# A change to a kernel

A Trainium2 kernel in raw Bass. Each change is traced through the code before it is run; then its result is given, and at the end why.

## The inputs

From the reference program:

~~~python
kernel_name = 'mk_xattn_ffn_d2_seqx_r8_0b6d4f'
~~~

The reference program's inputs, by name, type and shape:

~~~text
x: float32 [8, 128, 128]
ctx_1024: float32 [8, 128, 128]
fside_Bx16xSxS2_0: float32 [8, 16, 128, 128]
fside_SxS2_0: float32 [128, 128]
mask_BxS2_bf0: bool [8, 128]
L0_xattn_Wq: float32 [128, 128]
L0_xattn_bq: float32 [128]
L0_xattn_Wk: float32 [128, 128]
L0_xattn_bk: float32 [128]
L0_xattn_Wv: float32 [128, 128]
L0_xattn_bv: float32 [128]
L0_xattn_Wo: float32 [128, 128]
L0_xattn_bo: float32 [128]
L0_ffn_Wg: float32 [128, 8]
L0_ffn_W1: float32 [8, 128, 256]
L0_ffn_W2: float32 [8, 256, 128]
L1_xattn_Wq: float32 [128, 128]
L1_xattn_bq: float32 [128]
L1_xattn_Wk: float32 [128, 128]
L1_xattn_bk: float32 [128]
L1_xattn_Wv: float32 [128, 128]
L1_xattn_bv: float32 [128]
L1_xattn_Wo: float32 [128, 128]
L1_xattn_bo: float32 [128]
L1_ffn_ew: float32 [6, 3]
L1_ffn_act_w: float32 [6]
L1_ffn_We: float32 [20, 128, 128]
L1_ffn_be: float32 [20, 128]
L1_ffn_Wq: float32 [6, 128, 128]
L1_ffn_Wk: float32 [6, 128, 128]
L1_ffn_Wv: float32 [6, 128, 128]
L1_ffn_Wo: float32 [6, 128, 128]
L1_ffn_ln_g: float32 [128]
L1_ffn_ln_b: float32 [128]
~~~

## The kernel

This version passes the check below. Parts that the changes do not touch are left out, as marked.

~~~python
from contextlib import ExitStack
import concourse.bass as bass
from concourse import mybir
F32 = mybir.dt.float32
U8 = mybir.dt.uint8
U32 = mybir.dt.uint32
ALU = mybir.AluOpType
ACT = mybir.ActivationFunctionType
AX_X = mybir.AxisListType.X
NB = 8
T = 128
E = 128
H0, D0 = 16, 8
G1, H1 = 8, 8
NEXP, HID = 8, 256
H3, D3 = 8, 16
NODES = 6
SCALE0 = D0 ** -0.5
SCALE1 = 2 ** -0.5
# ... lines 20 to 22 left out
class Batch:
    def __init__(self, reg, off):
        self.reg, self.off = reg, off
        self.n = off if reg is None else 2 * reg + off
        self.p = off % 2
        self.turn = off // 2 if reg is None else reg + off // 2
    def before(self, k):
        off = self.off - k
        if self.reg is None and not 0 <= off < NB:
            return None
        return Batch(self.reg, off)
def over_batches(eng, step, lag, second=None, last=None, first=0):
    ahead = 4 if lag > 2 else 2
    for t in range(first, ahead):
        if t == 1 and second:
            second()
        step(Batch(None, t))
    with eng.Fori(0, (NB - ahead) // 2) as i:
        for off in (ahead, ahead + 1):
            step(Batch(i, off))
    for t in range(NB, NB + lag):
        if t == NB + lag - 1 and last:
            last()
        step(Batch(None, t))
def node_sources(c):
    nsrc = min(c + 1, 5)
    first = sum(min(k + 1, 5) for k in range(c))
    snode = c - nsrc
    return (c, snode + 1, snode + nsrc // 2 + 1), (first + nsrc - 1, first, first + nsrc // 2)
def xattn_ffn_kernel(nc, x_h, ctxT_h, fside_h, mask_h, wa_h, wb_h, wc_h, wd_h, cols_h, rows_h, out_h):
    ctx = ExitStack()
    with ctx:
        def sb(name, shape, dt=F32):
            return ctx.enter_context(nc.sbuf_tensor(name, shape, dt))
        def sem(name):
            return ctx.enter_context(nc.semaphore(name))
        x_all = sb("x_all", [T, NB, E])
# ... lines 60 to 64 left out
        wc = sb("wc", [E, 4, 128])
# ... lines 66 to 69 left out
        w1 = wb[:, NEXP:NEXP + NEXP * HID].rearrange("p (k m) -> p k m", m=128)
# ... lines 71 to 75 left out
        bv_row, bo_row, bqkv1_row, bo1_row, g_row, b_row = (
            rows[:, 0, :], rows[:, 1, :], rows[:, 2:5, :], rows[:, 5, :], rows[:, 6, :], rows[:, 7, :])
        ident = sb("ident", [128, 128])
# ... lines 79 to 81 left out
        minus_half = sb("minus_half", [128, NB])
        iota8 = sb("iota8", [128, NEXP])
        half_am = sb("half_am", [T, T])
        pad_all = sb("pad_all", [T, NB, T])
        nodesT = sb("nodesT", [E, NODES + 1, NB, T])
# ... lines 87 to 90 left out
        def part(tile2, start, *shape):
            size = 1
            for n in shape:
                size *= n
            names = "abcd"[:len(shape)]
# ... lines 96 to 107 stand in the diff
        rstd_a = sb("rstd_a", [T, NB])
        xn_a, xnT_a = nodesT[:, 1, :, :], nodesT[:, 2, :, :]
        kT_all = nodesT[:, 3, :, :]
        qT_all, v_all = nodesT[:, 4, :, :], nodesT[:, 5, :, :]
# ... lines 112 to 124 left out
        xbo = sb("xbo", [T, 2, E])
        gsm = sb("gsm", [T, 2, 8, NEXP])
        gidx = sb("gidx", [T, 2, 8], U32)
        gcol = sb("gcol", [T, 2, 8])
        comb = sb("comb", [T, 2, NEXP])
        relu_h = part(flat_c, 0, 2, 4, T)
        h2 = part(flat_b, 0, 2, 16, T)
        kv_all = sb("kv_all", [T, NB, 2, E])
        q1 = sb("q1", [T, 2, E])
        pr0 = part(flat_a, 0, 2, 512)
        pr1 = part(flat_a, 1024, 2, 512)
        sc1 = part(flat_a, 2048, 2, 512)
        m1 = sb("m1", [T, 2, 64])
        e1 = part(flat_a, 3072, 2, 512)
        l1 = sb("l1", [T, 2, 64])
        rl1 = sb("rl1", [T, 2, 64])
        ev = part(flat_c, 1024, 2, G1, E)
        ctx1 = sb("ctx1", [T, 2, E])
        ctx1T = sb("ctx1T", [E, 2, T])
# ... lines 144 to 156 left out
        ps = ctx.enter_context(nc.psum_tensor("ps", [128, 8, 512], F32))
# ... lines 158 to 222 left out
        def _(pool):
# ... lines 224 to 246 left out
            def attn0(t):
                if (b := t.before(0)) is not None:
                    pool.wait_ge(s["a_k"], 2)
                    pool.wait_ge(s["a_s_ps"], 4 * b.n + 4)
                    pool.tensor_tensor(km[:, b.p, 8:16, :],
                                       kT_all[:, b.n, :].unsqueeze(1).to_broadcast([E, 8, T]),
                                       head0[:, 8:16].unsqueeze(2).to_broadcast([E, 8, T]),
                                       ALU.mult).then_inc(s["a_km_pool"], 1)
                if (b := t.before(2)) is not None:
                    pool.wait_ge(s["a_x"], b.n + 1)
                    pool.wait_ge(ld["rows"], 16)
                    pool.tensor_tensor(xbo[:, b.p, :], x_all[:, b.n, :], bo_row, ALU.add).then_inc(s["a_xbo"], 1)
                if (b := t.before(0)) is not None:
                    pool.wait_ge(s["a_bias"], 2 * b.n + 2)
                    pool.tensor_tensor(am[:, b.p, :], half_am[:, :], pad_all[:, b.n, :],
                                       ALU.add).then_inc(s["a_am"], 1)
                    pool.wait_ge(s["a_am"], b.n + 1)
                    for half in range(2):
                        pool.wait_ge(fs_landed[b.p][half], 16 * (b.turn + 1))
                        heads = fs[:, b.p, 8 * half:8 * half + 8, :]
                        pool.tensor_tensor(heads, heads, am[:, b.p, :].unsqueeze(1).to_broadcast([T, 8, T]),
                                           ALU.add).then_inc(s["a_bias"], 1)
            pool.sem_inc(s["a_bias"], 4)
# ... lines 270 to 283 stand in the diff
                    pool.tensor_tensor(
                        ev[:, b.p, :, :].rearrange("p s (l h e) -> p l h s e", h=H1, e=2)[:, :, :, :, 1],
                        e1[:, b.p, :].rearrange("p (l h s) -> p l h s", h=H1, s=G1),
# ... lines 287 to 294 stand in the diff
                    kv = kv_all[:, b.n, 0, :].rearrange("p (s h e) -> p h s e", h=H1, e=2)[:, :, :, 1]
                    pool.tensor_tensor(
# ... lines 297 to 308 stand in the diff
                if (i := at(0)) is not None:
                    c, b = ITEMS[i]
                    pool.wait_ge(s["d_qqk"], i + 1)
                    if i >= 3:
                        pool.wait_ge(s["d_s_ps"], 2 * (i - 2))
                    pool.tensor_tensor(km3[:, i % 3, :, :],
                                       qqk[:, b, 2, :].unsqueeze(1).to_broadcast([E, H3, T]),
                                       head3[:, :].unsqueeze(2).to_broadcast([E, H3, T]),
                                       ALU.mult).then_inc(s["d_km"], 1)
                if (b := to_finish(at, 7)) is not None:
                    pool.tensor_tensor(xb[:, b, :], x_all[:, b, :], b_row, ALU.add).then_inc(s["e_xb"], 1)
                    pool.wait_ge(s["e_veps"], b + 1)
                    pool.tensor_tensor(rstd_a[:, b:b + 1], veps_a[:, b:b + 1], minus_half[:, 0:1],
# ... lines 322 to 324 left out
        def _(pe):
# ... lines 326 to 331 left out
            for b in range(NB):
                last = pe.matmul(ps[:, 6 + b // 4, 128 * (b % 4):128 * (b % 4) + 128], ctxT[:, b, :], wa[:, 2, :],
# ... lines 334 to 350 left out
            def attn0(t):
                front, back, done = t.before(1), t.before(2), t.before(3)
                def scores(b, k):
# ... lines 354 to 361 left out
                def turn(b, k):
                    pe.wait_ge(s["a_exp"], 4 * b.n + k + 1)
                    pe.wait_ge(s["a_pT_dve" if k % 2 == 0 else "a_pT_act"], 2 * b.n + k // 2 + 2)
                    for h in range(4):
                        last = pe.transpose(ps[:, 4 + k % 2, 128 * h:128 * h + 128], prob[:, b.p, 4 * k + h, :],
# ... lines 367 to 371 left out
                if done is not None:
# ... lines 373 to 377 left out
                    for u in range(4):
                        for j in range(4):
                            last = pe.matmul(ps[32 * j:32 * j + 32, 7, 0:128],
# ... lines 381 to 400 left out
            def keys_values1():
                pe.wait_ge(ld["wc"], 16)
                pe.wait_ge(s["a_nmax"], 4 * NB + 4)
                for b in range(NB):
                    last = pe.matmul(ps[:, b // 2, 256 * (b % 2):256 * (b % 2) + 256], ctxT[:, b, :],
# ... lines 406 to 412 left out
            def fold_weights():
# ... lines 414 to 418 left out
                for c in range(NODES):
# ... lines 420 to 425 left out
                    pe.matmul(ps[:, bank, 384:512], beT[:, c, 2:3].to_broadcast([E, 128]), wd[:, 6, c, :],
                              start=True, stop=True).then_inc(s["f_w_ps"], 1)
                pe.wait_ge(s["f_w"], NODES)
                for c in range(NODES):
                    pe.matmul(ps[:, 7, 2 * c:2 * c + 1], wd[:, 4, c, :], beT[:, c, 0:1], start=True, stop=True)
# ... lines 431 to 438 stand in the diff
                        pe.wait_ge(s["b_y"], 8 * b.n + 4 + e)
                    for k in (2 * e, 2 * e + 1):
                        last = pe.matmul(ps[:, 4 + e // 4, 128 * (e % 4):128 * (e % 4) + 128], h2[:, b.p, k, :],
                                         w2[:, k, :], start=(k % 2 == 0), stop=(k % 2 == 1))
# ... lines 443 to 480 stand in the diff
                    for g in range(G1):
# ... lines 482 to 518 stand in the diff
                def turn(i, k):
                    pe.wait_ge(s["d_exp"], 8 * i + 4 * k + 4)
                    if i >= 1:
                        pe.wait_ge(s["d_pT_act" if k else "d_pT_dve"], i)
                    for h in range(4):
                        last = pe.transpose(ps[:, 4 + k, 128 * h:128 * h + 128], p3[:, i % 2, 4 * k + h, :],
                                            ident[:, :])
                    last.then_inc(s["d_pT_ps"], 1)
# ... lines 527 to 529 left out
                if (i := at(0)) is not None:
# ... lines 531 to 534 left out
                    else:
                        pe.wait_ge(s["n_xnT"], b + 1)
                    if i >= 1:
                        pe.wait_ge(s["d_v"], i)
                    pe.matmul(ps[:, 6, 0:128], wres[:, c, :], nodesT[:, sq, b, :], start=True, stop=True)
# ... lines 540 to 550 left out
                def scores(i, k):
# ... lines 552 to 573 left out
                if back is not None:
# ... lines 575 to 582 left out
                    for u in range(2):
                        for j in range(4):
                            last = pe.matmul(ps[32 * j:32 * j + 32, 7, 0:128],
# ... lines 586 to 590 left out
        def _(act):
# ... lines 592 to 596 left out
            for n in range(2):
                act.wait_ge(s["a_proj_ps"], n + 1)
                act.activation(kT_all[:, 4 * n:4 * n + 4, :], ps[:, 4 + n, :], ACT.Identity, bias=bk_half[:, 0:1],
                               scale=0.5 * SCALE0).then_inc(s["a_k"], 1)
            for n in range(2):
                act.wait_ge(s["a_xnT_ps"], 4 * n + 4)
                act.activation(xnT_a[:, 4 * n:4 * n + 4, :], ps[:, n, :], ACT.Copy).then_inc(s["a_xnT"], 1)
# ... lines 604 to 606 left out
            act.sem_inc(s["a_pT_act"], 2)
            act.sem_inc(s["a_r"], 1)
            def attn0(t):
                front, back = t.before(1), t.before(2)
                def turned(b, k):
                    act.wait_ge(s["a_pT_ps"], 4 * b.n + k + 5)
                    act.wait_ge(s["a_pv_ps"], b.n + 1)
                    act.activation(probT[:, 4 * k:4 * k + 4, :], ps[:, 5, :], ACT.Copy).then_inc(s["a_pT_act"], 1)
                def exps(b, k):
                    act.wait_ge(s["a_nmax"], 4 * b.n + k + 5)
                    for h in range(4 * k, 4 * k + 4):
                        last = act.activation(prob[:, b.p, h, :], fs[:, b.p, h, :], ACT.Exp, scale=-1.0,
                                              bias=nmax[:, b.p, h:h + 1], accum_out=den[:, b.p, h:h + 1])
                    last.then_inc(s["a_exp"], 1)
                if front is not None:
                    if front.reg is not None or front.off >= 1:
# ... lines 623 to 632 stand in the diff
                    act.wait_ge(s["a_r_ps"], back.n + 1)
                    act.activation(r_bc[:, back.p, :], ps[:, 6, 0:128], ACT.Copy).then_inc(s["a_r"], 1)
# ... lines 635 to 669 stand in the diff
                    if i >= 2:
                        act.wait_ge(s["d_pT_ps"], 2 * i - 3 + k)
                        act.wait_ge(s["d_rden"], i - 1)
                    for h in range(4):
                        act.activation(p3[:, i % 2, 4 * k + h, :],
                                       ps[:, 2 * (i % 2) + k, 128 * h:128 * h + 128], ACT.Exp,
# ... lines 676 to 679 left out
                if (i := at(4)) is not None:
# ... lines 681 to 683 left out
                    act.activation(p3T[:, 4:8, :], ps[:, 5, :], ACT.Copy).then_inc(s["d_pT_act"], 1)
                if (b := to_norm(at, 1)) is not None:
                    act.wait_ge(s["n_xnT_ps"], b + 1)
# ... lines 687 to 699 left out
        def _(dve):
# ... lines 701 to 703 left out
                dve.memset(tile[:, :, :], 0.0).then_inc(s["v_zeroed"], 1)
# ... lines 705 to 728 left out
            def attn0(t):
                front, back, done = t.before(1), t.before(2), t.before(3)
                def turned(b, k):
                    dve.wait_ge(s["a_pT_ps"], 4 * b.n + k + 5)
                    dve.wait_ge(s["a_pv_ps"], b.n + 1)
                    dve.tensor_copy(probT[:, 4 * k:4 * k + 4, :].rearrange("p h t -> p (h t)"),
                                    ps[:, 4, :]).then_inc(s["a_pT_dve"], 1)
                def neg_scores(b, k):
                    dve.wait_ge(s["a_s_ps"], 4 * b.n + k + 9)
                    if k % 2 == 0:
                        dve.wait_ge(s["a_bias"], 2 * b.n + k // 2 + 5)
                    dve.sem_inc(s["passed"], 1)
                    for h in range(4 * k, 4 * k + 4):
                        last = dve.tensor_tensor_reduce(
                            fs[:, b.p, h, :], ps[:, k, 128 * (h % 4):128 * (h % 4) + 128], fs[:, b.p, h, :],
                            -2.0, 3.0e38, ALU.add, ALU.min, nmax[:, b.p, h:h + 1])
                    last.then_inc(s["a_nmax"], 1)
                if front is not None:
                    neg_scores(front, 0)
                    neg_scores(front, 1)
                if done is not None:
                    dve.wait_ge(s["a_pv_ps"], done.n + 2)
                    dve.wait_ge(s["a_r"], done.n + 2)
                    dve.tensor_tensor(ctxn[:, done.p, :], ps[:, 7, 0:128], r_bc[:, done.p, :],
                                      ALU.mult).then_inc(s["a_ctxn"], 1)
                if back is not None:
                    dve.wait_ge(s["a_exp"], 4 * back.n + 4)
                    dve.reciprocal(rden[:, back.p, :], den[:, back.p, :]).then_inc(s["a_rden"], 1)
                    turned(back, 0)
                    dve.wait_ge(s["a_rden"], back.n + 2)
                    dve.tensor_copy(rrow[:, back.p, :].rearrange("p (h d) -> p h d", d=D0),
                                    rden[:, back.p, :].unsqueeze(2).to_broadcast([T, H0, D0])).then_inc(s["a_rrow"], 1)
                if done is not None:
                    dve.wait_ge(s["a_o_ps"], done.n + 1)
                    dve.wait_ge(s["a_xbo"], done.n + 1)
                    dve.tensor_tensor(x_all[:, done.n, :], ps[:, 7, 128:256], xbo[:, done.p, :],
                                      ALU.add).then_inc(s["a_x"], 1)
                if front is not None:
                    b = front
                    if b.reg is not None or b.off >= 1:
# ... lines 769 to 774 stand in the diff
                    dve.tensor_copy(qT[:, b.p, :], qT_all[:, b.n, :]).then_inc(s["a_qT"], 1)
                    dve.wait_ge(s["a_k"], 2)
                    dve.tensor_tensor(km[:, b.p, 0:8, :],
# ... lines 778 to 785 stand in the diff
                    neg_scores(front, 3)
            def keys_values1():
                for n in range(4):
                    dve.wait_ge(s["kv_ps"], n + 1)
                    dve.tensor_tensor(kv_all[:, 2 * n:2 * n + 2, :, :],
                                      ps[:, n, :].rearrange("p (b k e) -> p b k e", k=2, e=E),
                                      bqkv1_row[:, 1:3, :].unsqueeze(1).to_broadcast([T, 2, 2, E]),
                                      ALU.add).then_inc(s["kv"], 1)
            over_batches(dve, attn0, 3, last=keys_values1)
            def fold_weights():
                for k, e, f in ((0, 0, 1.0), (1, 1, SCALE3), (2, 2, 1.0), (3, 2, 1.0)):
                    dve.tensor_scalar(scl[:, :, k], ew[:, :, e], f, None, ALU.mult).then_inc(s["f_scl"], 1)
                dve.wait_ge(s["f_scl"], 4)
                dve.wait_ge(ld["wd"], 16)
                for c in range(NODES):
                    dve.wait_ge(s["f_w_ps"], c + 1)
                    dve.tensor_tensor(wf[:, c, :, :], ps[:, FOLD_BANKS[c % 3], :].rearrange("p (k e) -> p k e", e=128),
                                      scl[:, c, :].unsqueeze(2).to_broadcast([E, 4, 128]),
                                      ALU.mult).then_inc(s["f_w"], 1)
                dve.wait_ge(s["f_b_ps"], 1)
                dve.tensor_tensor(bias3[:, :, 1:3], ps[:, 7, 0:2 * NODES].rearrange("p (c k) -> p c k", k=2),
                                  scl[:, :, 0:2], ALU.mult).then_inc(s["f_bias"], 1)
                dve.tensor_tensor(wres[:, :, :], wd[:, 7, :, :], ew[:, :, 0:1].to_broadcast([E, NODES, 128]),
# ... lines 809 to 829 stand in the diff
                    dve.wait_ge(s["b_y"], 8 * b.n + e + 8)
# ... lines 831 to 975 stand in the diff
                    ln_step("n", Batch(None, b))
            def norm3_apply(b):
                if b >= 2:
                    dve.wait_ge(s["n_xnT_ps"], b - 1)
                ln_apply("n", Batch(None, b))
            def norm3_start():
                for b in range(2):
# ... lines 983 to 990 stand in the diff
                back = at(4)
                if back is not None:
                    dve.wait_ge(s["d_exp"], 8 * back + 8)
                    dve.reciprocal(rden3[:, back % 2, :], den3[:, back % 2, :]).then_inc(s["d_rden"], 1)
# ... lines 995 to 997 left out
                    dve.tensor_copy(rrow[:, back % 2, :].rearrange("p (h d) -> p h d", d=D3),
                                    rden3[:, back % 2, :].unsqueeze(2).to_broadcast([T, H3, D3])).then_inc(s["d_rrow"], 1)
                if (i := at(5)) is not None:
                    c, b = ITEMS[i]
                    dve.wait_ge(s["d_o_ps"], i + 1)
                    dve.scalar_tensor_tensor(out=nodesT[:, c + 1, b, :], in0=ps[:, 7, 256:384],
                                             scalar=act_w[:, c:c + 1], in1=qqk[:, b, 0, :],
                                             op0=ALU.mult, op1=ALU.add).then_inc(s["d_node"], 1)
# ... lines 1006 to 1093 left out
~~~

## The check

Each version is built for the chip and then run in the instruction-level simulator with its race detector on. The run must end, and the outputs must be finite and agree with the reference within bounds. A version can fail by a data race, a semaphore race, a deadlock, NaN or inf, wrong values, a read of memory that it has not written, or a refusal by the build. The simulator fills memory that was never written with NaN and refuses most reads of bytes that still belong to an earlier tile.

## Change 1, to the kernel above

~~~diff
--- before.py
+++ after.py
@@ -96,12 +96,17 @@
             return tile2[:, start:start + size].rearrange(
                 "p (%s) -> p %s" % (" ".join(names), " ".join(names)), **dict(zip(names, shape)))
         flat_a, flat_b, flat_c = (t.rearrange("p a b -> p (a b)") for t in (big_a[:, :, :], big_b[:, :, :], big_c[:, :, :]))
-        stats = sb("stats", [T, 2, 6])
-        mv = sb("mv", [T, 2, 2])
-        veps = sb("veps", [T, 2])
-        rstd = sb("rstd", [T, 2])
-        xn = sb("xn", [T, 2, E])
+        stats, mv, veps, rstd, xn = {}, {}, {}, {}, {}
+        for norm in "bc":
+            stats[norm] = sb("stats_" + norm, [T, 2, 6])
+            mv[norm] = sb("mv_" + norm, [T, 2, 2])
+            veps[norm] = sb("veps_" + norm, [T, 2])
+            rstd[norm] = sb("rstd_" + norm, [T, 2])
+            xn[norm] = sb("xn_" + norm, [T, 2, E])
+        for tiles in (stats, mv, veps, rstd, xn):
+            tiles["n"] = tiles["c"]
         xnT = sb("xnT", [E, 2, T])
+        xn1T = sb("xn1T", [E, 2, T])
         stats_a = sb("stats_a", [T, NB, 6])
         mv_a = sb("mv_a", [T, NB, 2])
         veps_a = sb("veps_a", [T, NB])
@@ -270,14 +275,16 @@
             over_batches(pool, attn0, 2)
             def rstd_of(name, b):
                 pool.wait_ge(s[name + "_veps"], b.n + 1)
-                pool.tensor_tensor(rstd[:, b.p:b.p + 1], veps[:, b.p:b.p + 1], minus_half[:, 0:1],
+                pool.tensor_tensor(rstd[name][:, b.p:b.p + 1], veps[name][:, b.p:b.p + 1], minus_half[:, 0:1],
                                    ALU.pow).then_inc(s[name + "_rstd"], 1)
-            def moe(t):
-                if (b := t.before(0)) is not None:
-                    rstd_of("b", b)
-            over_batches(pool, moe, 0)
-            def attn1(t):
-                if (b := t.before(2)) is not None:
+            def moe_attn1(t):
+                cur, cur1, back1 = t.before(0), t.before(3), t.before(4)
+                if cur1 is not None:
+                    rstd_of("c", cur1)
+                if cur is not None:
+                    rstd_of("b", cur)
+                if back1 is not None:
+                    b = back1
                     pool.wait_ge(s["c_exp"], b.n + 1)
                     pool.wait_ge(s["c_ctx_ps"], b.n + 1)
                     vv = kv_all[:, b.n, 1, :].rearrange("p (s h e) -> p h s e", h=H1, e=2)[:, :, :, 1]
@@ -287,8 +294,8 @@
                         vv.unsqueeze(1).to_broadcast([T, G1, H1, G1]), ALU.mult).then_inc(s["c_ev1"], 1)
                     pool.wait_ge(s["c_x"], b.n + 1)
                     pool.tensor_tensor(xbo[:, b.p, :], x_all[:, b.n, :], bo1_row, ALU.add).then_inc(s["c_xbo"], 1)
-                if (b := t.before(0)) is not None:
-                    rstd_of("c", b)
+                if cur1 is not None:
+                    b = cur1
                     pool.wait_ge(s["c_q"], b.n + 2)
                     pool.wait_ge(s["c_sc"], b.n + 1)
                     qv = q1[:, b.p, :].rearrange("p (l h e) -> p l h e", h=H1, e=2)[:, :, :, 1]
@@ -297,12 +304,16 @@
                         pr1[:, b.p, :].rearrange("p (l h s) -> p l h s", h=H1, s=G1),
                         qv.unsqueeze(3).to_broadcast([T, G1, H1, G1]),
                         kv.unsqueeze(1).to_broadcast([T, G1, H1, G1]), ALU.mult).then_inc(s["c_pr1"], 1)
+                    pool.wait_ge(s["c_pr0"], b.n + 1)
+                    pool.wait_ge(s["c_pr1"], b.n + 1)
+                    pool.tensor_tensor(sc1[:, b.p, :], pr0[:, b.p, :], pr1[:, b.p, :], ALU.add).then_inc(s["c_sc"], 1)
             def norm3(b):
                 rstd_of("n", Batch(None, b))
             def norm3_start():
                 for b in range(2):
                     norm3(b)
-            over_batches(pool, attn1, 2, last=norm3_start)
+            pool.sem_inc(s["c_sc"], 2)
+            over_batches(pool, moe_attn1, 4, last=norm3_start)
             def nodes(at):
                 if (b := to_norm(at, 2)) is not None:
                     norm3(b)
@@ -431,8 +442,8 @@
                     last = pe.matmul(ps[:, 7, 2 * c + 1:2 * c + 2], wd[:, 5, c, :], beT[:, c, 1:2],
                                      start=True, stop=True)
                 last.then_inc(s["f_b_ps"], 1)
-            def moe(t):
-                front, back = t.before(1), t.before(2)
+            def moe_attn1(t):
+                cur, front, back, cur1, back1 = (t.before(k) for k in range(5))
                 def experts_out(b, e):
                     pe.wait_ge(s["b_h2"], 4 * b.n + e // 2 + 1)
                     if e % 4 == 0:
@@ -443,38 +454,42 @@
                     if e % 4 == 3:
                         last.then_inc(s["b_y_ps"], 1)
                 def experts_in(b, k):
-                    if b.reg is not None or b.off >= 1:
-                        pe.wait_ge(s["b_h2"], 4 * b.n + k - 3)
+                    if b.reg is not None or b.off >= 1 or k >= 2:
+                        pe.wait_ge(s["b_relu"], 4 * b.n + k - 1)
                     for m in range(4):
-                        last = pe.matmul(ps[:, k, 128 * m:128 * m + 128], w1[:, 4 * k + m, :], xnT[:, b.p, :],
+                        last = pe.matmul(ps[:, k % 2, 128 * m:128 * m + 128], w1[:, 4 * k + m, :], xnT[:, b.p, :],
                                          start=True, stop=True)
                     last.then_inc(s["b_h_ps"], 1)
                 if front is not None:
                     pe.wait_ge(s["b_xnT"], front.n + 1)
                     pe.matmul(ps[:, 6, 128:128 + NEXP], xnT[:, front.p, :], wg, start=True,
                               stop=True).then_inc(s["b_gate_ps"], 1)
-                for k in range(4):
-                    if front is not None:
-                        experts_in(front, k)
-                    if back is not None:
-                        experts_out(back, 2 * k)
-                        experts_out(back, 2 * k + 1)
-                if (b := t.before(0)) is not None:
-                    pe.wait_ge(s["b_xn"], b.n + 1)
-                    pe.wait_ge(s["b_gexp"], b.n + 1)
-                    pe.transpose(ps[:, 6, 0:128], xn[:, b.p, :], ident[:, :]).then_inc(s["b_xnT_ps"], 1)
-            def attn1(t):
-                cur, front, back = t.before(0), t.before(1), t.before(2)
-                if front is not None:
-                    b = front
-                    pe.wait_ge(s["c_pr0"], b.n + 1)
-                    pe.wait_ge(s["c_sub"], b.n + 1)
-                    pe.matmul(ps[:, 2, :], ident[:, :], pr0[:, b.p, :], start=True, stop=False)
-                    pe.wait_ge(s["c_pr1"], b.n + 1)
-                    pe.matmul(ps[:, 2, :], ident[:, :], pr1[:, b.p, :], start=False,
-                              stop=True).then_inc(s["c_sc"], 1)
-                if back is not None:
-                    b = back
+                    experts_in(front, 0)
+                if back is not None:
+                    experts_out(back, 0)
+                    experts_out(back, 1)
+                if front is not None:
+                    experts_in(front, 1)
+                if back is not None:
+                    experts_out(back, 2)
+                    experts_out(back, 3)
+                if cur1 is not None:
+                    b = cur1
+                    pe.wait_ge(s["c_xn"], b.n + 1)
+                    pe.wait_ge(s["c_q"], b.n + 1)
+                    pe.transpose(ps[:, 2, 0:128], xn["c"][:, b.p, :], ident[:, :]).then_inc(s["c_xnT_ps"], 1)
+                if back is not None:
+                    experts_out(back, 4)
+                    experts_out(back, 5)
+                if cur1 is not None:
+                    pe.wait_ge(s["c_xnT"], b.n + 1)
+                    pe.matmul(ps[:, 2, 128:256], xn1T[:, b.p, :], wc[:, 0, :], start=True,
+                              stop=True).then_inc(s["c_q_ps"], 1)
+                if back is not None:
+                    experts_out(back, 6)
+                    experts_out(back, 7)
+                if back1 is not None:
+                    b = back1
                     pe.wait_ge(s["c_ev0"], b.n + 1)
                     pe.wait_ge(s["c_ev1"], b.n + 1)
                     pe.wait_ge(s["c_ctx"], b.n + 1)
@@ -482,37 +497,31 @@
                         last = pe.matmul(ps[:, 3, 0:128], ident[:, :], ev[:, b.p, g, :],
                                          start=(g == 0), stop=(g == G1 - 1))
                     last.then_inc(s["c_ctx_ps"], 1)
+                if front is not None:
+                    experts_in(front, 2)
+                if back1 is not None:
+                    b = back1
                     pe.wait_ge(s["c_ctx"], b.n + 2)
                     pe.wait_ge(s["c_x"], b.n + 2)
-                    pe.transpose(ps[:, 4, 0:128], ctx1[:, b.p, :], ident[:, :]).then_inc(s["c_ctxT_ps"], 1)
-                if cur is not None:
-                    b = cur
-                    pe.wait_ge(s["c_xn"], b.n + 1)
-                    pe.wait_ge(s["c_q"], b.n + 1)
-                    pe.transpose(ps[:, 0, 0:128], xn[:, b.p, :], ident[:, :]).then_inc(s["c_xnT_ps"], 1)
-                if back is not None:
-                    b = back
+                    pe.transpose(ps[:, 7, 0:128], ctx1[:, b.p, :], ident[:, :]).then_inc(s["c_ctxT_ps"], 1)
+                if (b := cur) is not None:
+                    pe.wait_ge(s["b_xn"], b.n + 1)
+                    pe.wait_ge(s["b_gexp"], b.n + 1)
+                    pe.transpose(ps[:, 6, 0:128], xn["b"][:, b.p, :], ident[:, :]).then_inc(s["b_xnT_ps"], 1)
+                if front is not None:
+                    experts_in(front, 3)
+                if back1 is not None:
+                    b = back1
                     pe.wait_ge(s["c_ctxT"], b.n + 1)
-                    pe.matmul(ps[:, 4, 128:256], ctx1T[:, b.p, :], wc[:, 3, :], start=True,
+                    pe.matmul(ps[:, 7, 128:256], ctx1T[:, b.p, :], wc[:, 3, :], start=True,
                               stop=True).then_inc(s["c_o_ps"], 1)
-                if cur is not None:
-                    b = cur
-                    pe.wait_ge(s["c_xnT"], b.n + 1)
-                    pe.matmul(ps[:, 0, 128:256], xnT[:, b.p, :], wc[:, 0, :], start=True,
-                              stop=True).then_inc(s["c_q_ps"], 1)
-            def attn1_start():
-                pe.wait_ge(s["b_h2"], 4 * NB)
-                pe.sem_inc(s["c_sc"], 2)
-                pe.sem_inc(s["c_ctx_ps"], 2)
-                attn1(Batch(None, 0))
             def norm3(b):
                 pe.wait_ge(s["n_xn"], b + 1)
                 if b >= 1:
                     pe.wait_ge(s["n_xnT"], b)
-                pe.transpose(ps[:, 7, 384:512], xn[:, b % 2, :], ident[:, :]).then_inc(s["n_xnT_ps"], 1)
-            over_batches(pe, moe, 2, second=fold_weights, last=attn1_start)
-            pe.wait_ge(s["b_y"], 8 * NB + 8)
-            over_batches(pe, attn1, 2, last=lambda: norm3(0), first=1)
+                pe.transpose(ps[:, 7, 384:512], xn["n"][:, b % 2, :], ident[:, :]).then_inc(s["n_xnT_ps"], 1)
+            pe.sem_inc(s["c_ctx_ps"], 2)
+            over_batches(pe, moe_attn1, 4, second=fold_weights, last=lambda: norm3(0))
             pe.wait_ge(s["c_x"], NB + 2)
             pe.wait_ge(s["f_wres"], 1)
             def nodes(at):
@@ -623,10 +632,10 @@
                         act.wait_ge(s["a_rden"], front.n)
                         act.wait_ge(s["a_pT_ps"], 4 * front.n)
                     exps(front, 0)
+                if back is not None:
+                    turned(back, 1)
+                if front is not None:
                     exps(front, 1)
-                if back is not None:
-                    turned(back, 1)
-                if front is not None:
                     exps(front, 2)
                 if back is not None:
                     turned(back, 3)
@@ -635,35 +644,49 @@
                 if front is not None:
                     exps(front, 3)
             over_batches(act, attn0, 2)
-            def moe(t):
-                if (b := t.before(1)) is not None:
+            def moe_attn1(t):
+                cur, front, cur1, back1 = (t.before(k) for k in (0, 1, 3, 4))
+                def relu(b, k):
+                    act.wait_ge(s["b_h_ps"], 4 * b.n + k + 1)
+                    if b.reg is not None or b.off >= 1 or k >= 2:
+                        act.wait_ge(s["b_h2"], 4 * b.n + k - 1)
+                    act.activation(relu_h[:, k % 2, :, :], ps[:, k % 2, :], ACT.Relu).then_inc(s["b_relu"], 1)
+                def square(b, k):
+                    act.wait_ge(s["b_relu"], 4 * b.n + k + 1)
+                    act.activation(h2[:, b.p, 4 * k:4 * k + 4, :], relu_h[:, k % 2, :, :],
+                                   ACT.Square).then_inc(s["b_h2"], 1)
+                if front is not None:
+                    b = front
                     act.wait_ge(s["b_gmax"], b.n + 1)
                     act.activation(gsm[:, b.p, 0, :], ps[:, 6, 128:128 + NEXP], ACT.Exp, bias=gcol[:, b.p, 0:1],
                                    accum_out=gcol[:, b.p, 1:2]).then_inc(s["b_gexp"], 1)
-                    for k in range(4):
-                        act.wait_ge(s["b_h_ps"], 4 * b.n + k + 1)
-                        if b.reg is not None or b.off >= 1 or k >= 2:
-                            act.wait_ge(s["b_h2"], 4 * b.n + k - 1)
-                        act.activation(relu_h[:, k % 2, :, :], ps[:, k, :], ACT.Relu).then_inc(s["b_relu"], 1)
-                if (b := t.before(0)) is not None:
+                    for k in range(2):
+                        relu(b, k)
+                        square(b, k)
+                if (b := cur1) is not None:
+                    act.wait_ge(s["c_xnT_ps"], b.n + 1)
+                    act.activation(xn1T[:, b.p, :], ps[:, 2, 0:128], ACT.Copy).then_inc(s["c_xnT"], 1)
+                if front is not None:
+                    relu(front, 2)
+                if (b := back1) is not None:
+                    act.wait_ge(s["c_ctxT_ps"], b.n + 1)
+                    act.activation(ctx1T[:, b.p, :], ps[:, 7, 0:128], ACT.Copy).then_inc(s["c_ctxT"], 1)
+                if (b := cur) is not None:
                     act.wait_ge(s["b_xnT_ps"], b.n + 1)
                     act.activation(xnT[:, b.p, :], ps[:, 6, 0:128], ACT.Copy).then_inc(s["b_xnT"], 1)
+                if front is not None:
+                    square(front, 2)
+                    relu(front, 3)
+                if (b := cur1) is not None:
+                    act.wait_ge(s["c_sub"], b.n + 1)
+                    act.activation(e1[:, b.p, :], sc1[:, b.p, :], ACT.Exp, scale=SCALE1).then_inc(s["c_exp"], 1)
+                if front is not None:
+                    square(front, 3)
             act.sem_inc(s["b_gexp"], 1)
-            over_batches(act, moe, 1)
-            def attn1(t):
-                if (b := t.before(1)) is not None:
-                    act.wait_ge(s["c_sub"], b.n + 2)
-                    act.activation(e1[:, b.p, :], sc1[:, b.p, :], ACT.Exp, scale=SCALE1).then_inc(s["c_exp"], 1)
-                if (b := t.before(2)) is not None:
-                    act.wait_ge(s["c_ctxT_ps"], b.n + 1)
-                    act.activation(ctx1T[:, b.p, :], ps[:, 4, 0:128], ACT.Copy).then_inc(s["c_ctxT"], 1)
-                if (b := t.before(0)) is not None:
-                    act.wait_ge(s["c_xnT_ps"], b.n + 1)
-                    act.activation(xnT[:, b.p, :], ps[:, 0, 0:128], ACT.Copy).then_inc(s["c_xnT"], 1)
             def norm3(b):
                 act.wait_ge(s["n_xnT_ps"], b + 1)
                 act.activation(nodesT[:, 0, b, :], ps[:, 7, 384:512], ACT.Copy).then_inc(s["n_xnT"], 1)
-            over_batches(act, attn1, 2, last=lambda: norm3(0))
+            over_batches(act, moe_attn1, 4, last=lambda: norm3(0))
             def nodes(at):
                 def exps(i, k):
                     act.wait_ge(s["d_max"], 2 * i + k + 1)
@@ -769,6 +792,7 @@
                         dve.wait_ge(s["a_pv_ps"], b.n)
                     dve.tensor_copy(spread0(v_spread[:, b.p, :]),
                                     v_all[:, b.n, :].rearrange("p (j v d) -> p v j d", v=4, d=D0)).then_inc(s["a_vs"], 1)
+                    neg_scores(front, 2)
                 if (b := t.before(0)) is not None:
                     dve.wait_ge(s["a_q"], 2)
                     dve.wait_ge(s["a_s_ps"], 4 * b.n + 4)
@@ -778,8 +802,6 @@
                                       kT_all[:, b.n, :].unsqueeze(1).to_broadcast([E, 8, T]),
                                       head0[:, 0:8].unsqueeze(2).to_broadcast([E, 8, T]),
                                       ALU.mult).then_inc(s["a_km_dve"], 1)
-                if front is not None:
-                    neg_scores(front, 2)
                 if back is not None:
                     turned(back, 2)
                 if front is not None:
@@ -809,21 +831,22 @@
                                   ALU.mult).then_inc(s["f_wres"], 1)
                 dve.tensor_tensor(bias3[:, :, 0], beT[:, :, 0], ew[:, :, 0], ALU.mult).then_inc(s["f_bias"], 1)
             def ln_stats(name, b):
-                dve.bn_stats(stats[:, b.p, :], x_all[:, b.n, :]).then_inc(s[name + "_stats"], 1)
+                dve.sem_inc(s["passed"], 1)
+                dve.bn_stats(stats[name][:, b.p, :], x_all[:, b.n, :]).then_inc(s[name + "_stats"], 1)
             def ln_mean(name, b):
                 dve.wait_ge(s[name + "_stats"], b.n + 1)
                 dve.sem_inc(s["passed"], 1)
-                dve.bn_aggr(mv[:, b.p, :], stats[:, b.p, :]).then_inc(s[name + "_mv"], 1)
+                dve.bn_aggr(mv[name][:, b.p, :], stats[name][:, b.p, :]).then_inc(s[name + "_mv"], 1)
             def ln_eps(name, b):
                 dve.wait_ge(s[name + "_mv"], b.n + 1)
-                dve.tensor_scalar(veps[:, b.p:b.p + 1], mv[:, b.p, 1:2], 1e-5, None,
+                dve.tensor_scalar(veps[name][:, b.p:b.p + 1], mv[name][:, b.p, 1:2], 1e-5, None,
                                   ALU.add).then_inc(s[name + "_veps"], 1)
             def ln_apply(name, b):
                 dve.wait_ge(s[name + "_rstd"], b.n + 1)
-                dve.tensor_scalar(xn[:, b.p, :], x_all[:, b.n, :], mv[:, b.p, 0:1], rstd[:, b.p:b.p + 1],
-                                  ALU.subtract, ALU.mult).then_inc(s[name + "_xn"], 1)
-            def moe(t):
-                cur, front, back = t.before(0), t.before(1), t.before(2)
+                dve.tensor_scalar(xn[name][:, b.p, :], x_all[:, b.n, :], mv[name][:, b.p, 0:1],
+                                  rstd[name][:, b.p:b.p + 1], ALU.subtract, ALU.mult).then_inc(s[name + "_xn"], 1)
+            def moe_attn1(t):
+                cur, front, back, cur1, back1 = (t.before(k) for k in range(5))
                 def weighted(b, e):
                     if e % 4 == 0:
                         dve.wait_ge(s["b_y_ps"], 2 * b.n + e // 4 + 1)
@@ -831,145 +854,133 @@
                     dve.scalar_tensor_tensor(out=x_all[:, b.n, :], in0=ps[:, 4 + e // 4, 128 * (e % 4):128 * (e % 4) + 128],
                                              scalar=comb[:, b.p, e:e + 1], in1=x_all[:, b.n, :],
                                              op0=ALU.mult, op1=ALU.add).then_inc(s["b_y"], 1)
-                def squares(b, k):
-                    dve.wait_ge(s["b_relu"], 4 * b.n + k + 1)
-                    dve.tensor_tensor(h2[:, b.p, 4 * k:4 * k + 4, :],
-                                      ps[:, k, :].rearrange("q (m t) -> q m t", t=T),
-                                      relu_h[:, k % 2, :, :], ALU.mult).then_inc(s["b_h2"], 1)
                 if back is not None:
                     dve.wait_ge(s["b_comb"], back.n + 1)
+                if cur1 is not None:
+                    dve.wait_ge(s["b_y"], 8 * cur1.n + 16)
+                    ln_stats("c", cur1)
                 if cur is not None:
                     dve.wait_ge(s["a_x"], cur.n + 3)
                     ln_stats("b", cur)
+                if cur1 is not None:
+                    ln_mean("c", cur1)
+                if cur is not None:
+                    ln_mean("b", cur)
                 if front is not None:
                     b = front
                     n, p = b.n, b.p
-                    logits = ps[:, 6, 128:128 + NEXP]
                     dve.wait_ge(s["b_gate_ps"], n + 1)
-                    dve.tensor_reduce(gcol[:, p, 0:1], logits, AX_X, ALU.max, negate=True).then_inc(s["b_gmax"], 1)
-                if cur is not None:
-                    ln_mean("b", cur)
-                if front is not None:
-                    squares(front, 0)
+                    dve.tensor_reduce(gcol[:, p, 0:1], ps[:, 6, 128:128 + NEXP], AX_X, ALU.max,
+                                      negate=True).then_inc(s["b_gmax"], 1)
+                if cur1 is not None:
+                    ln_eps("c", cur1)
                 if cur is not None:
                     ln_eps("b", cur)
+                if back1 is not None:
+                    b1 = back1
+                    dve.wait_ge(s["c_exp"], b1.n + 1)
+                    dve.wait_ge(s["c_ctx_ps"], b1.n + 1)
+                    vv = kv_all[:, b1.n, 1, :].rearrange("p (s h e) -> p h s e", h=H1, e=2)[:, :, :, 0]
+                    dve.tensor_tensor(
+                        ev[:, b1.p, :, :].rearrange("p s (l h e) -> p l h s e", h=H1, e=2)[:, :, :, :, 0],
+                        e1[:, b1.p, :].rearrange("p (l h s) -> p l h s", h=H1, s=G1),
+                        vv.unsqueeze(1).to_broadcast([T, G1, H1, G1]), ALU.mult).then_inc(s["c_ev0"], 1)
                 if front is not None:
                     dve.wait_ge(s["b_gexp"], n + 2)
                     dve.reciprocal(gcol[:, p, 2:3], gcol[:, p, 1:2]).then_inc(s["b_rsum"], 1)
-                    squares(front, 1)
+                if cur1 is not None:
+                    ln_apply("c", cur1)
+                if front is not None:
                     dve.wait_ge(s["b_rsum"], n + 1)
                     dve.tensor_scalar(gsm[:, p, 1, :], gsm[:, p, 0, :], gcol[:, p, 2:3], None,
                                       ALU.mult).then_inc(s["b_prob"], 1)
-                if back is not None:
-                    weighted(back, 0)
+                if back1 is not None:
+                    dve.tensor_reduce(l1[:, b1.p, :], e1[:, b1.p, :].rearrange("p (g s) -> p g s", s=G1), AX_X,
+                                      ALU.add).then_inc(s["c_l"], 1)
                 if front is not None:
                     dve.wait_ge(s["b_prob"], n + 1)
                     dve.sem_inc(s["passed"], 1)
                     dve.max(gsm[:, p, 2, :], gsm[:, p, 1, :]).then_inc(s["b_top"], 1)
-                if back is not None:
-                    weighted(back, 1)
+                if cur is not None:
+                    ln_apply("b", cur)
                 if front is not None:
                     dve.wait_ge(s["b_top"], n + 1)
                     dve.sem_inc(s["passed"], 1)
                     dve.max_index(gidx[:, p, :], gsm[:, p, 2, :], gsm[:, p, 1, :]).then_inc(s["b_idx"], 1)
                     dve.scalar_tensor_tensor(out=gcol[:, p, 3:4], in0=gsm[:, p, 2, 0:1], scalar=1e-8,
                                              in1=gsm[:, p, 2, 1:2], op0=ALU.add, op1=ALU.add).then_inc(s["b_gden"], 1)
-                if back is not None:
-                    weighted(back, 2)
-                if front is not None:
-                    squares(front, 2)
+                if back1 is not None:
+                    dve.wait_ge(s["c_l"], b1.n + 1)
+                    dve.reciprocal(rl1[:, b1.p, :], l1[:, b1.p, :]).then_inc(s["c_rl"], 1)
+                if front is not None:
                     dve.wait_ge(s["b_idx"], n + 1)
                     dve.tensor_copy(gcol[:, p, 4:6], gidx[:, p, 0:2]).then_inc(s["b_idxf"], 1)
                     dve.wait_ge(s["b_gden"], n + 1)
                     dve.reciprocal(gcol[:, p, 6:7], gcol[:, p, 3:4]).then_inc(s["b_rgden"], 1)
                 if back is not None:
-                    weighted(back, 3)
+                    weighted(back, 0)
                 if front is not None:
                     dve.wait_ge(s["b_rgden"], n + 1)
                     dve.tensor_scalar(gsm[:, p, 3, 0:2], gsm[:, p, 2, 0:2], gcol[:, p, 6:7], None,
                                       ALU.mult).then_inc(s["b_w"], 1)
-                if cur is not None:
-                    ln_apply("b", cur)
+                if back is not None:
+                    weighted(back, 1)
                 if front is not None:
                     dve.wait_ge(s["b_w"], n + 1)
                     dve.wait_ge(s["b_idxf"], n + 1)
                     for k, name in ((0, "b_c1"), (1, "b_c2")):
                         dve.tensor_scalar(gsm[:, p, 4 + k, :], iota8[:, :], gcol[:, p, 4 + k:5 + k],
                                           gsm[:, p, 3, k:k + 1], ALU.is_equal, ALU.mult).then_inc(s[name], 1)
-                    squares(front, 3)
+                if back is not None:
+                    weighted(back, 2)
+                if front is not None:
                     dve.wait_ge(s["b_c1"], n + 1)
                     dve.wait_ge(s["b_c2"], n + 1)
                     dve.tensor_tensor(comb[:, p, :], gsm[:, p, 4, :], gsm[:, p, 5, :], ALU.add).then_inc(s["b_comb"], 1)
                 if back is not None:
-                    for e in range(4, 8):
-                        weighted(back, e)
-            dve.wait_ge(s["iota_ready"], NEXP)
-            dve.wait_ge(s["v_zeroed"], 2)
-            dve.sem_inc(s["b_y"], 8)
-            def attn1(t):
-                cur, front, back = t.before(0), t.before(1), t.before(2)
-                if back is not None:
-                    b = back
-                    dve.wait_ge(s["c_exp"], b.n + 1)
-                    dve.wait_ge(s["c_ctx_ps"], b.n + 1)
-                    vv = kv_all[:, b.n, 1, :].rearrange("p (s h e) -> p h s e", h=H1, e=2)[:, :, :, 0]
-                    dve.tensor_tensor(
-                        ev[:, b.p, :, :].rearrange("p s (l h e) -> p l h s e", h=H1, e=2)[:, :, :, :, 0],
-                        e1[:, b.p, :].rearrange("p (l h s) -> p l h s", h=H1, s=G1),
-                        vv.unsqueeze(1).to_broadcast([T, G1, H1, G1]), ALU.mult).then_inc(s["c_ev0"], 1)
-                    dve.tensor_reduce(l1[:, b.p, :], e1[:, b.p, :].rearrange("p (g s) -> p g s", s=G1), AX_X,
-                                      ALU.add).then_inc(s["c_l"], 1)
-                if cur is not None:
-                    dve.wait_ge(s["b_y"], 8 * cur.n + 16)
-                    ln_stats("c", cur)
-                    ln_mean("c", cur)
-                    ln_eps("c", cur)
-                if front is not None:
-                    b = front
-                    dve.wait_ge(s["c_sc"], b.n + 3)
-                    scores = ps[:, 2, :].rearrange("p (g s) -> p g s", s=G1)
-                    dve.tensor_reduce(m1[:, b.p, :], scores, AX_X, ALU.max).then_inc(s["c_m"], 1)
-                    dve.wait_ge(s["c_m"], b.n + 1)
-                    dve.tensor_tensor(sc1[:, b.p, :].rearrange("p (g s) -> p g s", s=G1), scores,
-                                      m1[:, b.p, :].unsqueeze(2).to_broadcast([T, 64, G1]),
-                                      ALU.subtract).then_inc(s["c_sub"], 1)
-                if back is not None:
-                    b = back
-                    dve.wait_ge(s["c_l"], b.n + 1)
-                    dve.reciprocal(rl1[:, b.p, :], l1[:, b.p, :]).then_inc(s["c_rl"], 1)
-                    dve.wait_ge(s["c_rl"], b.n + 1)
-                    dve.wait_ge(s["c_ctx_ps"], b.n + 3)
-                    dve.tensor_tensor(ctx1[:, b.p, :].rearrange("p (g e) -> p g e", e=2),
-                                      ps[:, 3, 0:128].rearrange("p (g e) -> p g e", e=2),
-                                      rl1[:, b.p, :].unsqueeze(2).to_broadcast([T, 64, 2]),
-                                      ALU.mult).then_inc(s["c_ctx"], 1)
-                if cur is not None:
-                    ln_apply("c", cur)
-                if back is not None:
-                    b = back
-                    dve.wait_ge(s["c_o_ps"], b.n + 1)
-                    dve.wait_ge(s["c_xbo"], b.n + 1)
-                    dve.tensor_tensor(x_all[:, b.n, :], ps[:, 4, 128:256], xbo[:, b.p, :],
-                                      ALU.add).then_inc(s["c_x"], 1)
-                if cur is not None:
-                    b = cur
+                    weighted(back, 3)
+                if cur1 is not None:
+                    b = cur1
                     dve.wait_ge(s["c_q_ps"], b.n + 1)
-                    dve.tensor_tensor(q1[:, b.p, :], ps[:, 0, 128:256], bqkv1_row[:, 0, :],
+                    dve.wait_ge(s["c_sc"], b.n + 1)
+                    dve.tensor_tensor(q1[:, b.p, :], ps[:, 2, 128:256], bqkv1_row[:, 0, :],
                                       ALU.add).then_inc(s["c_q"], 1)
                     dve.wait_ge(s["c_q"], b.n + 2)
-                    dve.wait_ge(s["c_sc"], b.n + 1)
                     qv = q1[:, b.p, :].rearrange("p (l h e) -> p l h e", h=H1, e=2)[:, :, :, 0]
                     kk = kv_all[:, b.n, 0, :].rearrange("p (s h e) -> p h s e", h=H1, e=2)[:, :, :, 0]
                     dve.tensor_tensor(
                         pr0[:, b.p, :].rearrange("p (l h s) -> p l h s", h=H1, s=G1),
                         qv.unsqueeze(3).to_broadcast([T, G1, H1, G1]),
                         kk.unsqueeze(1).to_broadcast([T, G1, H1, G1]), ALU.mult).then_inc(s["c_pr0"], 1)
-            def attn1_start():
-                dve.sem_inc(s["c_q"], 1)
-                dve.sem_inc(s["c_sub"], 1)
-                dve.sem_inc(s["c_ctx"], 1)
-                dve.sem_inc(s["c_x"], 2)
-                attn1(Batch(None, 0))
+                if back is not None:
+                    for e in range(4, 8):
+                        weighted(back, e)
+                if back1 is not None:
+                    dve.wait_ge(s["c_rl"], b1.n + 1)
+                    dve.wait_ge(s["c_ctx_ps"], b1.n + 3)
+                    dve.tensor_tensor(ctx1[:, b1.p, :].rearrange("p (g e) -> p g e", e=2),
+                                      ps[:, 3, 0:128].rearrange("p (g e) -> p g e", e=2),
+                                      rl1[:, b1.p, :].unsqueeze(2).to_broadcast([T, 64, 2]),
+                                      ALU.mult).then_inc(s["c_ctx"], 1)
+                if cur1 is not None:
+                    b = cur1
+                    dve.wait_ge(s["c_sc"], b.n + 3)
+                    scores = sc1[:, b.p, :].rearrange("p (g s) -> p g s", s=G1)
+                    dve.tensor_reduce(m1[:, b.p, :], scores, AX_X, ALU.max).then_inc(s["c_m"], 1)
+                    dve.wait_ge(s["c_m"], b.n + 1)
+                    dve.tensor_tensor(scores, scores, m1[:, b.p, :].unsqueeze(2).to_broadcast([T, 64, G1]),
+                                      ALU.subtract).then_inc(s["c_sub"], 1)
+                if back1 is not None:
+                    dve.wait_ge(s["c_o_ps"], b1.n + 1)
+                    dve.wait_ge(s["c_xbo"], b1.n + 1)
+                    dve.tensor_tensor(x_all[:, b1.n, :], ps[:, 7, 128:256], xbo[:, b1.p, :],
+                                      ALU.add).then_inc(s["c_x"], 1)
+            dve.wait_ge(s["iota_ready"], NEXP)
+            dve.wait_ge(s["v_zeroed"], 2)
+            dve.sem_inc(s["b_y"], 8)
+            dve.sem_inc(s["c_q"], 1)
+            dve.sem_inc(s["c_ctx"], 1)
+            dve.sem_inc(s["c_x"], 2)
             def norm3_stats(b):
                 dve.wait_ge(s["c_x"], b + 3)
                 for ln_step in (ln_stats, ln_mean, ln_eps):
@@ -983,8 +994,7 @@
                     norm3_stats(b)
                 for b in range(2):
                     norm3_apply(b)
-            over_batches(dve, moe, 2, second=fold_weights, last=attn1_start)
-            over_batches(dve, attn1, 2, last=norm3_start, first=1)
+            over_batches(dve, moe_attn1, 4, second=fold_weights, last=norm3_start)
             dve.wait_ge(s["f_w"], NODES)
             dve.wait_ge(s["f_bias"], 2)
             def nodes(at):
~~~

### Trace

1. Hunks in order.
 - Norm tiles become per-norm dicts ("n" aliases "c"), and `xn1T` is added.
 - Pool merges `moe` and `attn1` into `moe_attn1` (lag 4). It gains the `sc1 = pr0 + pr1` add and owns `c_sc` and its start of 2.
 - PE merges likewise. Experts use banks 0 and 1 (`k % 2`), q uses bank 2, ctx bank 3, experts out 4 and 5, gate 6, and the ctx transpose and output projection move from bank 4 to bank 7.
 - Act: `turned(back, 1)` moves ahead of `exps(front, 1)`, and `square` replaces the DVE product.
 - DVE: `neg_scores(front, 2)` moves earlier, the bodies merge, and the starts of `c_q`, `c_ctx`, `c_x` move ahead of the loop.

2. Loop trips. With lag 4, `ahead` is 4: steps 0..3, then the loop twice with offsets 4 and 5 (n = 4,5 then 6,7), then 8..11. `before(4)` at offset 4 gives n = 2i, so 0 and 2. At t=11 only `back1` = 7 is live. `last` runs between steps 10 and 11 on all four engines.

3. Attn0 moves. Could `neg_scores(front, 2)` block on the km of `cur`, now behind it? It needs scores of `front`, whose km was made a step earlier, and `a_bias`, which pool raises for `front` a step earlier. `turned(back, 2)` already stood behind it. On act, `turned(back, 1)` needs exps of `back`, done a step earlier. The PE order of scores and turns is partly left out; the printed lines show no cycle.

4. Experts in banks 0/1. `experts_in(b, k)` waits `b_relu >= 4n+k-1`: for n=0, k=2 that is 1, the relu of k=0 in the same bank; for n=1, k=0 it is 3, the relu of k=2. Act's `b_h2 >= 4n+k-1` frees `relu_h[k%2]` by the same count. `square` reads only `relu_h` and waits `b_relu >= 4n+k+1`; relu squared equals the former product. `h2[b.p]` is rewritten for n at step n+1; PE read it for n-2 at step n, ahead of the `b_h_ps` that act waits on.

5. Middle trip for deadlock, t=5: cur 5, front 4, back 3, cur1 2, back1 1.
 - DVE gets `b_y >= 32` from step 4, then the stats; `b_gate_ps >= 5` comes from PE's opening lines, and `c_exp >= 2` from step 4.
 - `b_gexp >= 6` is act's first output. `c_xn` follows pool's `rstd_of("c")`, issued first.
 - PE transposes into bank 2; act copies after the relus of k=0,1, whose matmuls precede it on PE; then comes the q matmul.
 - PE finishes `experts_out` 6 and 7 and the ctx sum before waiting `c_ctx >= 3`. Ahead of that increment DVE needs only `b_y_ps`, `c_q_ps` and `c_ctx_ps`, all issued earlier by PE.
 - Act's ctxT copy sits behind relu 2, whose matmul PE issued before the transpose. Then come `b_xnT`, `experts_in(front, 3)` and the o matmul.
 - Pool's score add waits `c_pr0 >= 3`, which DVE issues before its own `c_sc >= 5`. No cycle appears.

6. Score buffers. Could pool's add for batch b overwrite `sc1[b.p]` before act read batch b-2? Earlier in that step pool waited `c_exp >= back1+1 = b`, which includes b-2. `pr0` and `q1` are rewritten after DVE's `c_sc >= b+1`, which with the start of 2 includes the add of b-2, behind its `c_pr1` wait. `e1[b.p]` is rewritten after `c_sub`, hence after pool's later `c_sc`, past ev1 of b-2. Only pool now raises `c_sc`. The start of `c_sub` is gone, matched by act's `c_sub >= b.n+1`.

7. Regions and the "n" alias. `relu_h` takes columns 0..1023 of `flat_c` and `ev` 1024..3071, so they do not overlap; `h2` is in `flat_b`, the score tiles in `flat_a`. "n" reuses the "c" tiles after batch 7's `ln_apply` at step 10; PE's read of `xn["c"]` is covered by DVE's wait on `c_q_ps`. The SBUF growth is about 2 KiB per partition and the total cannot be formed.

8. Banks 2, 3 and 6. Transposes into bank 2 wait `c_q >= n+1`, covering DVE's read of columns 128:256; the q matmul waits `c_xnT`. Bank 3 waits `c_ctx >= n+1`. Bank 6 waits `b_gexp >= cur+1` before columns 0:128, although that read was of 128:136. The waits here guard whole banks, as the Trainium skill's page on PSUM asks: guard by bank and quadrant, since disjoint columns still collide.

9. Bank 7 in the steady state. The ctx transpose waits `c_x >= n+2` (DVE's previous read of 128:256), and the o matmul waits `c_ctxT`. Ordered.

10. Bank 7 at the tail. Before step 11 PE runs `norm3(0)`: `pe.transpose(ps[:, 7, 384:512], xn["n"][:, b % 2, :], ...)`, raising `n_xnT_ps`. Act then reads `ps[:, 7, 384:512]` and raises `n_xnT`. PE's step 11 goes on to `pe.transpose(ps[:, 7, 0:128], ctx1[:, b.p, :], ...)` for batch 7. Does anything make it wait for act's read? Its waits, one by one:
 - `c_ev0 >= 8` and `c_ev1 >= 8`: these rest on `c_exp >= 8`, which act raises in step 10, ahead of its `norm3(0)`.
 - `c_ctx >= 8`, then 9: DVE needs `c_rl` and `c_ctx_ps >= 10`, neither from act.
 - `c_x >= 9`: two at the start plus batches 0..6, done in step 10.
 - `n_xnT`: PE's `norm3` waits on it only `if b >= 1`, and b is 0.
 So nothing orders act's read of bank 7 before PE's write to it, on all partitions. Before the change the ctx transpose was in bank 4 and this pair did not exist.

11. Could the other engines close it? DVE's `norm3_start` waits on `n_xnT_ps` only for b >= 2; pool waits `n_veps`. Act's step 11 comes after its read, but PE's transpose precedes anything act does there. In time, eight matmuls and DVE work stand between, so a real overlap is unlikely; that is a margin, not an ordering.

12. Weighing. The pipeline's counts, buffers and values hold, and no deadlock shows. What remains is the unordered pair in bank 7 at the last step: act's copy in `norm3(0)` against PE's ctx transpose for batch 7. A detector that goes by ordering would report it as a bank conflict; one that goes by simulated time could let it through. The forecast is a data race.

Verdict before the run: it fails with a data race (chance of passing: 38 in 100).

### Result

The version failed with a data race.

~~~text
PsumBankConflict: PSUM bank conflict (core 0): PE WRITE(ps) and the earlier Activation READ(ps) both use PSUM bank 7, partitions 0-31, and nothing orders them: the earlier instruction is Activation instruction #264 and engine PE is only synchronized with Activation instructions through #263.
Prior Instruction I-4004 : ACT Activation wait:S[n_xnT_ps]>=1 out=[dt.float32@nodesT_set:[[7168, 128], [1, 128]]] in=[dt.float32@ps_set+3968:[[4096, 128], [1, 128]], 0, 1, 0] func=ActivationFunctionType.Copy  update:S[n_xnT]++1
Current Instruction I-1633 :  PE Matmult wait:S[c_x]>=9 out=[dt.float32@ps_set+3584:[[4096, 128], [1, 128]]] in=[dt.float32@ident_set:[[128, 128], [1, 128]], dt.float32@ctx1_set+128:[[256, 128], [1, 128]]] start_tensor_calc=True stop_tensor_calc=True is_transpose=True tile_size=(128, 128) tile_position=(0, 0)  update:S[c_ctxT_ps]++1
~~~

## Trying a fix

Step 10 of the trace found this fault. The prior instruction, I-4004 (Activation #264), is act's `norm3(0)` copy of bank 7, raising `n_xnT`; the current one, I-1633, is PE's transpose of `ctx1` after `c_x` >= 9, while PE is synchronized with Activation only through #263. PE needs a wait for `n_xnT` >= 1 in between.

~~~diff
--- before.py
+++ after.py
@@ -522,5 +522,8 @@
                 pe.transpose(ps[:, 7, 384:512], xn["n"][:, b % 2, :], ident[:, :]).then_inc(s["n_xnT_ps"], 1)
             pe.sem_inc(s["c_ctx_ps"], 2)
-            over_batches(pe, moe_attn1, 4, second=fold_weights, last=lambda: norm3(0))
+            def norm3_start():
+                norm3(0)
+                pe.wait_ge(s["n_xnT"], 1)
+            over_batches(pe, moe_attn1, 4, second=fold_weights, last=norm3_start)
             pe.wait_ge(s["c_x"], NB + 2)
             pe.wait_ge(s["f_wres"], 1)
~~~

The new wait puts act's copy before every PE write of step 11, the output projection included. It cannot deadlock: act's `norm3(0)` needs only its own step 10 and the `n_xnT_ps` that PE has already raised. Act's next `n_xnT` increment needs a later PE transpose, so the count is safe. Later PE writes to banks 0 to 6 follow `c_x` >= `NB + 2`. A hidden fault in the left-out node code is the remaining risk. Chance of passing: 88 in 100.

The patched version passed the check.

The pass confirms that PE's wait for `n_xnT` >= 1 orders the pair, with no deadlock; it was not run on a chip. The patch cures the fault with a real order and keeps the merged pipeline. It gives up one overlap: batch 7's eight context matmuls in bank 3 now also wait for act's copy. The wait could stand directly before the step 11 transpose instead.

## Why change 1 failed

The rule comes from the message and the Trainium skill's page on PSUM: guard by bank and quadrant, since other columns of a bank still collide. Before the change the context transpose and the output projection were in bank 4, apart from `norm3`'s bank, so no wait between them was needed. On a chip a real overlap would be a collision, but eight matmuls and DVE work stand between PE's two transposes into bank 7, which gives act time to finish its copy, so actual harm is unclear (not run).

The trace in hindsight. The forecast was right, and by the real cause: step 10 names the very pair, and the patched version passes once it is ordered. Step 5 is false where it says that ahead of `c_ctx` "DVE needs only `b_y_ps`, `c_q_ps` and `c_ctx_ps`". DVE there also waits on `b_gate_ps` from PE, `c_exp` and `b_gexp` from Act, `c_rstd`, `b_rstd` and `c_sc` from Pool, and on its own counts; at t=5 none of these needs the coming `c_ctx` increment, so the conclusion stands. Step 3 rests partly on left-out PE lines. The doubt in steps 11 and 12, whether a margin in time would satisfy the detector, is settled: the message objects that nothing orders the two.

To carry over. When a change moves work to another PSUM bank, list every other user of that bank, the prologue and tail callbacks included, and find what orders each two accesses by different engines that share a quadrant of it, two reads included, whatever columns they touch.
